# A change to a kernel

A Trainium2 kernel in raw Bass. Each change is traced through the code before it is run; then its result is given, and at the end why.

## The inputs

From the reference program:

~~~python
kernel_name = 'mk_sandwich_d2_jaxref_r8_e8e8c6'
~~~

The reference program's inputs, by name, type and shape:

~~~text
L0_attn_x: float32 [4, 512, 256]
L0_attn_W_in: float32 [1156, 256]
L0_attn_conv_w: float32 [640, 4]
L0_attn_conv_b: float32 [640]
L0_attn_A_log: float32 [4]
L0_attn_dt_bias: float32 [4]
L0_attn_D: float32 [4]
L0_attn_W_out: float32 [256, 512]
L0_ffn_W1: float32 [1024, 256]
L0_ffn_W2: float32 [256, 1024]
L0_ffn_W3: float32 [1024, 256]
L1_attn_memory: float32 [256, 128]
L1_attn_Wq: float32 [1024, 256]
L1_attn_Wk: float32 [1024, 128]
L1_attn_Wv: float32 [1024, 128]
L1_attn_Wo: float32 [256, 1024]
L1_attn_log_beta: float32 [8]
L1_attn_g_state: float32 [256]
L1_attn_b_state: float32 [256]
L1_attn_g_mem: float32 [128]
L1_attn_b_mem: float32 [128]
L1_ffn_ln1_w: float32 [256]
L1_ffn_ln2_w: float32 [256]
L1_ffn_kv_d_w: float32 [256, 64]
L1_ffn_q_d_w: float32 [256, 64]
L1_ffn_k_u_w: float32 [64, 128]
L1_ffn_v_u_w: float32 [64, 256]
L1_ffn_q_u_w: float32 [64, 128]
L1_ffn_rope_k_w: float32 [256, 128]
L1_ffn_rope_q_w: float32 [64, 128]
L1_ffn_o_w: float32 [256, 256]
L1_ffn_sh_gate: float32 [256, 128]
L1_ffn_sh_up: float32 [256, 128]
L1_ffn_sh_down: float32 [128, 256]
L1_ffn_r_gate: float32 [7, 256, 128]
L1_ffn_r_up: float32 [7, 256, 128]
L1_ffn_r_down: float32 [7, 128, 256]
L1_ffn_router_w: float32 [256, 7]
L1_ffn_router_b: float32 [7]
~~~

## The kernel

This version passes the check below. Parts that the changes do not touch are left out, as marked.

~~~python
from contextlib import ExitStack
import numpy as np
import concourse.bass as bass
from concourse import mybir
F32 = mybir.dt.float32
BF16 = mybir.dt.bfloat16
ALU = mybir.AluOpType
ACT = mybir.ActivationFunctionType
AX = mybir.AxisListType
P = 128
B, S, D = 4, 512, 256
TPB = S // P
TILES = B * TPB
# ... lines 14 to 24 left out
NHA, HDA, LAT = 16, 16, 64
NG = 4
NEXP, NR, INTER = 8, 7, 128
EPS = 1e-5
EPS_SSM = 1.1920929e-07
MASKED = -1e30
VEC = {}
_at = 0
for _name, _n in (("dt_bias", NH0), ("A_log", NH0), ("skip", NH0), ("conv_w", CJ * DCONV), ("conv_b", CJ),
                  ("log_beta", NHM), ("g_state", KD), ("b_state", KD), ("g_mem", 1), ("b_mem", 1),
                  ("ln1_w", KD), ("ln2_w", KD), ("router_b", NR)):
    VEC[_name] = (_at, _at + _n)
    _at += _n
NVEC = _at
def at(i, per, n):
    return i * per + n
def norm_stats(dve, src, stats, mv):
# ... lines 42 to 60 stand in the diff
            pool.memset(T["eps"][:], EPS)
            pool.memset(T["eps_ssm"][:], EPS_SSM)
def load_experts_block(nc, T, dram):
    with nc.Block() as block:
        @block.sync
# ... lines 66 to 72 stand in the diff
        def sb(name, shape, dt=F32):
            return ctx.enter_context(nc.sbuf_tensor(name, shape, dt))
        def sem(name):
            return ctx.enter_context(nc.semaphore(name))
        bank = [ctx.enter_context(nc.psum_tensor(f"m_bank{i}", [P, 512], F32)) for i in range(8)]
        stats = sb("m_stats", [P, TPB, 6])
        mv = sb("m_mv", [P, TPB, 2])
        var_eps = sb("m_var_eps", [P, TPB])
        rstd = sb("m_rstd", [P, TPB])
        xn = sb("m_xn", [P, TPB, D])
        xnT = sb("m_xnT", [P, KD, S])
        conv_in = sb("m_conv_in", [P, CJ, S + DCONV - 1])
        conv = sb("m_conv", [P, CJ, S])
        zs = sb("m_zs", [P, TPB, DI])
        neg_a = sb("m_neg_a", [P, NH0])
        dt_raw = sb("m_dt_raw", [P, TPB, NH0])
        nabs = sb("m_nabs", [P, TPB * NH0])
# ... lines 90 to 126 left out
        mv_ready, rstd_ready, xn_ready = sem("m_mv_ready"), sem("m_rstd_ready"), sem("m_xn_ready")
        xnT_in_psum, xnT_ready = sem("m_xnT_in_psum"), sem("m_xnT_ready")
        proj_done, conv_in_ready, conv_ready, silu_ready = (sem("m_" + n) for n in (
            "proj_done", "conv_in_ready", "conv_ready", "silu_ready"))
        dt_done, z_done, z_ready = sem("m_dt_done"), sem("m_z_done"), sem("m_z_ready")
        a_ready, nabs_ready, expn_ready, dA_ready = (sem("m_" + n) for n in (
            "a_ready", "nabs_ready", "expn_ready", "dA_ready"))
        xt_in_psum, xt_ready, bc_in_psum, cb_ready, cs_done, seg_ready, exp_ready = (sem("m_" + n) for n in (
            "xt_in_psum", "xt_ready", "bc_in_psum", "cb_ready", "cs_done", "seg_ready", "exp_ready"))
        xd_ready, xds_ready, W_ready, y_done, st_done, state_ready, yv_ready = (sem("m_" + n) for n in (
            "xd_ready", "xds_ready", "W_ready", "y_done", "st_done", "state_ready", "yv_ready"))
        ms_ready, rms_ready, yz_ready, yzT_in_psum, yzT_ready, o_done, omv_ready, ors_ready, x_ready = (
            sem("m_" + n) for n in ("ms_ready", "rms_ready", "yz_ready", "yzT_in_psum", "yzT_ready", "o_done",
                                    "omv_ready", "ors_ready", "x_ready"))
        block = ctx.enter_context(nc.Block())
        def tap(j, k):
            n = P if j < NH0 else DS
# ... lines 144 to 157 stand in the diff
                for t in range(TPB):
                    last = dve.bn_aggr(mv[:, t, :], stats[:, t, :])
                last.then_inc(mv_ready, 1)
            def normed_rows(b):
                dve.wait_ge(rstd_ready, at(b, 1, 1))
                for t in range(TPB):
                    last = dve.tensor_scalar(xn[:, t, :], X[:, b * TPB + t, :], mv[:, t, 0:1], rstd[:, t:t + 1],
                                             ALU.subtract, ALU.mult)
                last.then_inc(xn_ready, 1)
            def steps_and_conv(b):
                dve.memset(state[:], 0.0)
                dve.wait_ge(dt_done, at(b, 1, 1))
                dve.tensor_tensor(dt_raw[:], bank[0][:, 0:TPB * NH0].rearrange("p (t h) -> p t h", h=NH0),
                                  col("dt_bias").unsqueeze(1).to_broadcast([P, TPB, NH0]), ALU.add)
                dve.drain()
                raw = dt_raw[:].rearrange("p t h -> p (t h)")
                dve.scalar_tensor_tensor(nabs[:], raw, -1.0, raw, ALU.mult, ALU.min).then_inc(nabs_ready, 1)
# ... lines 175 to 193 left out
                dve.tensor_tensor(dA[:].rearrange("p (t h) -> p t h", h=NH0), dt[:],
                                  neg_a[:].unsqueeze(1).to_broadcast([P, TPB, NH0]), ALU.mult)
# ... lines 196 to 206 left out
            def chunks(b, more):
                def chunk_sums(t):
# ... lines 209 to 213 left out
                    dve.tensor_tensor(CBm[:], bank[3][:, P:2 * P], tri[:], ALU.mult).then_inc(cb_ready, 1)
                    dve.wait_ge(cs_done, c)
                    dve.tensor_tensor(diag[:], cs, ident[:].unsqueeze(1).to_broadcast([P, NH0, P]), ALU.mult)
                    dve.drain()
                    dve.tensor_reduce(cs_k[:], diag[:], AX.X, ALU.add)
# ... lines 219 to 246 left out
                def chunk_out(t):
# ... lines 248 to 250 left out
                    dve.tensor_tensor(X[:, b * TPB + t, :], X[:, b * TPB + t, :], onorm[:], ALU.add).then_inc(x_ready, 1)
# ... lines 252 to 254 left out
                for t in range(TPB):
                    chunk_state(t)
                    if t + 1 < TPB:
                        chunk_weights(t + 1)
                    if t + 2 < TPB:
                        chunk_sums(t + 2)
                    if t:
                        chunk_stats(t - 1)
                    if more and t == TPB - 1:
                        row_stats(b + 1)
                    chunk_gate(t)
                    if t:
                        chunk_out(t - 1)
                if more:
                    normed_rows(b + 1)
                chunk_stats(TPB - 1)
                chunk_out(TPB - 1)
                if more:
# ... lines 273 to 278 stand in the diff
            chunks(B - 1, False)
# ... lines 280 to 286 stand in the diff
                pool.drain()
                pool.tensor_tensor(rstd[:], var_eps[:], T["half_neg"][:, 0:TPB], ALU.pow).then_inc(rstd_ready, 1)
            def chunks(b, more):
                pool.wait_ge(dA_ready, at(b, 1, 1))
                four = lambda ap: ap.rearrange("p (h q) -> p h q", h=NH0)
                def chunk_inputs(t, between=None):
                    c = at(b, TPB, t + 1)
                    x4 = four(xt[:, t % 2, :])
                    pool.wait_ge(xt_ready, c)
                    if t >= 2:
                        pool.wait_ge(st_done, at(b, TPB, t - 1))
                        pool.wait_ge(yv_ready, at(b, TPB, t - 1))
                    pool.tensor_tensor(four(xd[:, t % 2, :]), x4, heads(dt[:, t, :]), ALU.mult).then_inc(xd_ready, 1)
                    pool.tensor_tensor(four(skip[:, t % 2, :]), x4, heads(skip_h), ALU.mult)
                    if between is not None:
                        out_rstd(between)
                    pool.wait_ge(exp_ready, c)
                    pool.tensor_tensor(dst[:], el[:], dt[:, t, :], ALU.mult)
# ... lines 305 to 309 left out
                    pool.wait_ge(omv_ready, at(b, TPB, t + 1))
                    pool.tensor_tensor(ove[:], omv[:, 1:2], T["eps"][:, 0:1], ALU.add)
                    pool.drain()
                    pool.tensor_tensor(ors[:], ove[:], T["half_neg"][:, 0:1], ALU.pow).then_inc(ors_ready, 1)
                chunk_inputs(0)
                chunk_inputs(1)
                for t in range(TPB):
                    pool.wait_ge(ms_ready, at(b, TPB, t + 1))
                    pool.tensor_tensor(ms_eps[:], ms[:], T["eps_ssm"][:, 0:1], ALU.add)
                    pool.drain()
                    pool.tensor_tensor(rms[:], ms_eps[:], T["half_neg"][:, 0:1], ALU.pow).then_inc(rms_ready, 1)
                    before = t - 1 if t else None
                    if t + 2 < TPB:
                        chunk_inputs(t + 2, before)
                    elif t:
                        out_rstd(before)
                if more:
# ... lines 327 to 333 stand in the diff
                o = to[:].rearrange("p (g two h) d -> p g two (h d)", two=2, h=span)
                pool.tensor_tensor(o[:, :, 0, :], a[:, :, 0, :], a[:, :, 1, :], ALU.add)
                pool.tensor_tensor(o[:, :, 1, :], a[:, :, 0, :], a[:, :, 1, :], ALU.subtract)
                pool.drain()
                src, to, span = to, src, 2 * span
            with pool.Fori(0, B - 1) as b:
                chunks(b, True)
# ... lines 341 to 347 stand in the diff
                for k in range(KD):
                    last = act.activation(xnT[:, k, :], bank[k][:], ACT.Copy)
                last.then_inc(xnT_ready, 1)
            def conv_and_gates(b):
                act.wait_ge(nabs_ready, at(b, 1, 1))
                act.activation(expn[:], nabs[:], ACT.Exp).then_inc(expn_ready, 1)
                for j in range(CJ):
                    n = P if j < NH0 else DS
                    act.wait_ge(proj_done, at(b, CJ, j + 1))
                    act.activation(conv_in[0:n, j, DCONV - 1:], bank[2 + j][0:n, :], ACT.Copy)
                    act.activation(conv[0:n, j, :], bank[2 + j][0:n, :], ACT.Identity, scale=tap(j, DCONV - 1),
                                   bias=vec[0:n, VEC["conv_b"][0] + j:VEC["conv_b"][0] + j + 1]).then_inc(conv_in_ready, 1)
                for t in range(TPB):
                    act.wait_ge(z_done, at(b, TPB, t + 1))
                    act.activation(zs[:, t, :], bank[1 + t][:], ACT.Silu).then_inc(z_ready, 1)
                for j in range(CJ):
                    n = P if j < NH0 else DS
# ... lines 365 to 388 left out
                chunk_inputs(0)
                chunk_inputs(1)
                for t in range(TPB):
                    act.wait_ge(yv_ready, at(b, TPB, t + 1))
                    act.activation(ysq[:], yv[:], ACT.Square, scale=float(DI) ** -0.5, accum_out=ms[:]).then_inc(ms_ready, 1)
                    if t:
                        chunk_columns(t - 1)
                    if t + 2 < TPB:
                        chunk_inputs(t + 2)
                chunk_columns(TPB - 1)
                if more:
                    columns(b + 1)
                    conv_and_gates(b + 1)
            columns(0)
            conv_and_gates(0)
            with act.Fori(0, B - 1) as b:
                chunks(b, True)
# ... lines 406 to 412 stand in the diff
                    for t in range(TPB):
                        last = pe.transpose(bank[k][:, t * P:(t + 1) * P], xn[:, t, k * P:(k + 1) * P], ident[:])
                last.then_inc(xnT_in_psum, 1)
            def projections(b, first):
                pe.wait_ge(xnT_ready, at(b, 1, 1))
                for t in range(TPB):
                    for k in range(KD):
                        last = pe.matmul(bank[0][:, t * NH0:(t + 1) * NH0], xnT[:, k, t * P:(t + 1) * P],
                                         w_in[:, k, WIN - NH0:WIN], start=k == 0, stop=k == KD - 1)
                last.then_inc(dt_done, 1)
                for j in range(CJ):
                    n = P if j < NH0 else DS
                    c0 = DI + j * P if j < NH0 else 2 * DI + (j - NH0) * DS
                    if not first and 2 + j in last_reader:
                        pe.wait_ge(last_reader[2 + j], at(b, TPB, 0))
                    for k in range(KD):
                        last = pe.matmul(bank[2 + j][0:n, :], w_in[:, k, c0:c0 + n], xnT[:, k, :], start=k == 0,
                                         stop=k == KD - 1)
                    last.then_inc(proj_done, 1)
                for t in range(TPB):
                    if t:
                        pe.wait_ge(conv_in_ready, at(b, CJ, t))
                    for k in range(KD):
                        last = pe.matmul(bank[1 + t][:], xnT[:, k, t * P:(t + 1) * P], w_in[:, k, 0:DI], start=k == 0,
                                         stop=k == KD - 1)
                    last.then_inc(z_done, 1)
            def chunks(b, more):
                def chunk_front(t):
                    cols = slice(t * P, (t + 1) * P)
# ... lines 442 to 446 left out
                    for h in range(NH0):
                        last = pe.transpose(bank[2][:, h * P:(h + 1) * P], conv[:, h, cols], ident[:])
                    last.then_inc(xt_in_psum, 1)
                    pe.transpose(bank[3][:, 0:DS], conv[0:DS, NH0, cols], ident[0:DS, 0:DS])
                    pe.matmul(bank[3][:, P:2 * P], conv[0:DS, NH0, cols], conv[0:DS, NH0 + 1, cols], start=True,
                              stop=True).then_inc(bc_in_psum, 1)
                    for h in range(NH0):
                        last = pe.matmul(bank[t % 2][:, h * P:(h + 1) * P], dA_rep[:, t * NH0 + h, :], tri[:],
# ... lines 455 to 469 left out
                def chunk_columns(t):
# ... lines 471 to 473 left out
                    for n in range(DI // P):
                        last = pe.transpose(bank[6][:, n * P:(n + 1) * P], yz[:, n * P:(n + 1) * P], ident[:])
                    last.then_inc(yzT_in_psum, 1)
                def chunk_out(t):
# ... lines 478 to 480 left out
                    for n in range(DI // P):
                        last = pe.matmul(bank[7][:, 0:D], yzT[:, n, :], w_out[:, n, :], start=n == 0,
# ... lines 483 to 485 left out
                pe.wait_ge(z_ready, at(b, TPB, TPB))
                pe.wait_ge(dA_ready, at(b, 1, 1))
                chunk_front(0)
                chunk_front(1)
                for t in range(TPB):
                    chunk_scan(t)
                    if t:
                        chunk_columns(t - 1)
                    if t + 2 < TPB:
                        chunk_front(t + 2)
                    if t:
                        chunk_out(t - 1)
                chunk_columns(TPB - 1)
                if more:
                    columns(b + 1)
                chunk_out(TPB - 1)
                if more:
# ... lines 503 to 508 stand in the diff
            chunks(B - 1, False)
def ffn_block(nc, T):
    X, ident, w1, w3, fly, had = (T[n] for n in ("X", "ident", "w1", "w3", "fly", "had"))
    with ExitStack() as ctx:
        def sb(name, shape, dt=F32):
            return ctx.enter_context(nc.sbuf_tensor(name, shape, dt))
        def sem(name):
            return ctx.enter_context(nc.semaphore(name))
        bank = [ctx.enter_context(nc.psum_tensor(f"f_bank{i}", [P, 512], F32)) for i in range(8)]
        stats = sb("f_stats", [P, TPB, 6])
        mv = sb("f_mv", [P, TPB, 2])
        var_eps = sb("f_var_eps", [P, TPB])
        rstd = sb("f_rstd", [P, TPB])
        xn = sb("f_xn", [P, TPB, D])
        xnT = sb("f_xnT", [P, KD, S])
        w2h = sb("f_w2h", [P, HT, D])
        act_gate = sb("f_act_gate", [P, 2, S])
# ... lines 526 to 532 left out
        mv_ready, rstd_ready, xn_ready = sem("f_mv_ready"), sem("f_rstd_ready"), sem("f_xn_ready")
# ... lines 534 to 538 left out
        block = ctx.enter_context(nc.Block())
        @block.gpsimd
        def _(pool):
            def row_rstd(g):
                pool.wait_ge(mv_ready, at(g, 1, 1))
                pool.tensor_tensor(var_eps[:], mv[:, :, 1], T["eps"][:, 0:TPB], ALU.add)
                pool.drain()
                pool.tensor_tensor(rstd[:], var_eps[:], T["half_neg"][:, 0:TPB], ALU.pow).then_inc(rstd_ready, 1)
            def group(g, final):
                if not final:
                    row_rstd(g + 1)
                for t in range(TPB):
                    pool.wait_ge(omv_ready, at(g, TPB, t + 1))
                    pool.tensor_tensor(ove[:, t:t + 1], omv[:, t, 1:2], T["eps"][:, 0:1], ALU.add)
                    pool.drain()
                    pool.tensor_tensor(ors[:, t:t + 1], ove[:, t:t + 1], T["half_neg"][:, 0:1],
                                       ALU.pow).then_inc(ors_ready, 1)
            row_rstd(0)
            with pool.Fori(0, B - 1) as g:
                group(g, False)
            group(B - 1, True)
        def normalise(dve, g):
            for t in range(TPB):
                dve.bn_stats(stats[:, t, :], X[:, g * TPB + t, :])
# ... lines 563 to 567 left out
            for t in range(TPB):
                last = dve.tensor_scalar(xn[:, t, :], X[:, g * TPB + t, :], mv[:, t, 0:1], rstd[:, t:t + 1],
                                         ALU.subtract, ALU.mult)
            last.then_inc(xn_ready, 1)
        @block.vector
        def _(dve):
            def group(g, final):
                for j in range(HT):
                    dve.wait_ge(up_done, at(g, HT, j + 1))
                    dve.wait_ge(gate_ready, at(g, HT, j + 1))
                    dve.tensor_tensor(hidden[:, j, :], bank[UP + j % 2][:], act_gate[:, j % 2, :],
                                      ALU.mult).then_inc(hidden_ready, 1)
                if not final:
                    normalise(dve, g + 1)
                for t in range(TPB):
                    dve.wait_ge(o_done, at(g, TPB, t + 1))
                    out = bank[OUT + t % 2][:, 0:D]
                    norm_stats(dve, out, ostats[:], omv[:, t, :]).then_inc(omv_ready, 1)
                    dve.wait_ge(ors_ready, at(g, TPB, t + 1))
                    dve.tensor_scalar(onorm[:, t % 2, :], out, omv[:, t, 0:1], ors[:, t:t + 1], ALU.subtract, ALU.mult)
                    dve.drain()
                    dve.tensor_tensor(X[:, g * TPB + t, :], X[:, g * TPB + t, :], onorm[:, t % 2, :],
                                      ALU.add).then_inc(x_ready, 1)
            normalise(dve, 0)
            with dve.Fori(0, B - 1) as g:
                group(g, False)
            group(B - 1, True)
        @block.scalar
        def _(act):
            def rows_out():
                for k in range(KD):
                    last = act.activation(xnT[:, k, :], bank[ROWS + k][:], ACT.Copy)
                last.then_inc(xnT_ready, 1)
            def group(g, final):
                for j in range(HT):
                    act.wait_ge(gate_done, at(g, HT, j + 1))
                    if j >= 2:
                        act.wait_ge(hidden_ready, at(g, HT, j - 1))
                    act.activation(act_gate[:, j % 2, :], bank[GATE + j % 2][:], ACT.Silu).then_inc(gate_ready, 1)
                if not final:
                    act.wait_ge(xnT_in_psum, at(g, 1, 2))
                    rows_out()
            for j in range(HT // 2):
                act.wait_ge(had_done, j + 1)
                act.activation(w2h[:, 2 * j:2 * j + 2, :], bank[j][:], ACT.Copy,
                               scale=float(HID) ** -0.5).then_inc(w2h_ready, 1)
            act.wait_ge(xnT_in_psum, 1)
            rows_out()
            with act.Fori(0, B - 1) as g:
                group(g, False)
            group(B - 1, True)
        @block.tensor
        def _(pe):
            def transposes(g):
                pe.wait_ge(xn_ready, at(g, 1, 1))
                for k in range(KD):
                    for t in range(TPB):
                        last = pe.transpose(bank[ROWS + k][:, t * P:(t + 1) * P], xn[:, t, k * P:(k + 1) * P], ident[:])
                last.then_inc(xnT_in_psum, 1)
            def group(g, final):
                pe.wait_ge(xnT_ready, at(g, 1, 1))
                for j in range(HT):
                    hs = slice(j * P, (j + 1) * P)
# ... lines 631 to 653 left out
            with pe.Fori(0, B - 1) as g:
                group(g, False)
            group(B - 1, True)
def memory_weights_block(nc, T):
    memory, wq, wk, wv, wo, ident, vec, G1, G2, G3 = (T[n] for n in (
        "memory", "wq", "wk", "wv", "wo", "ident", "vec", "G1", "G2", "G3"))
    col = lambda name: vec[:, VEC[name][0]:VEC[name][1]]
    with ExitStack() as ctx:
        def sb(name, shape, dt=F32):
            return ctx.enter_context(nc.sbuf_tensor(name, shape, dt))
        def sem(name):
            return ctx.enter_context(nc.semaphore(name))
# ... lines 666 to 680 left out
        block = ctx.enter_context(nc.Block())
        @block.vector
        def _(dve):
            dve.wait_ge(T["s_mem"], 16 * len(LOAD_MEM))
            for r in range(KN):
                dve.bn_stats(stats[:, r, :], memory[:, r, :])
            dve.drain()
            for r in range(KN):
                last = dve.bn_aggr(mv[:, r, :], stats[:, r, :])
            last.then_inc(mv_ready, 1)
            dve.wait_ge(rstd_ready, 1)
            for r in range(KN):
                last = dve.tensor_scalar(mn[:, r, :], memory[:, r, :], mv[:, r, 0:1], rstd[:, r:r + 1], ALU.subtract,
                                         ALU.mult)
            last.then_inc(mn_ready, 1)
            dve.wait_ge(beta_ready, 1)
            dve.tensor_scalar(beta[:], beta[:], 0.5, None, ALU.mult).then_inc(half_beta, 1)
            for j in range(NHM // 2):
                dve.wait_ge(kv_done, 2 * j + 2)
                dve.tensor_copy(VT[:, 2 * j:2 * j + 2, :], bank[2 * j + 1][:]).then_inc(vt_ready, 1)
            for n, (G, h) in enumerate(products):
                if n % 2:
                    dve.wait_ge(g_done, n + 1)
                    dve.tensor_copy(G[:, h, :, :], bank[n % 8][:]).then_inc(dve_out, 1)
        @block.gpsimd
        def _(pool):
            pool.wait_ge(mv_ready, 1)
            pool.tensor_tensor(var_eps[:], mv[:, :, 1], T["eps"][:, 0:KN], ALU.add)
            pool.drain()
            pool.tensor_tensor(rstd[:], var_eps[:], T["half_neg"][:, 0:KN], ALU.pow).then_inc(rstd_ready, 1)
            for t in range(TPB):
                pool.memset(T["V"][:, t, :, :], 0.0)
            for name in ("QP", "QA"):
                pool.memset(T[name][:], 0.0)
        @block.scalar
        def _(act):
            act.activation(beta[:], col("log_beta"), ACT.Exp).then_inc(beta_ready, 1)
            act.wait_ge(mnT_in_psum, 1)
            act.activation(mnT[:], bank[0][:, 0:NMEM], ACT.Identity, scale=col("g_mem"),
                           bias=col("b_mem")).then_inc(mnT_ready, 1)
            act.wait_ge(half_beta, 1)
            for j in range(NHM // 2):
                act.wait_ge(kv_done, 2 * j + 1)
                for i in range(2):
                    last = act.activation(KT[:, 2 * j + i, :], bank[2 * j][:, i * NMEM:(i + 1) * NMEM], ACT.Copy,
                                          scale=beta[:, 2 * j + i:2 * j + i + 1])
                last.then_inc(kt_ready, 1)
            for n, (G, h) in enumerate(products):
                if n % 2 == 0:
                    act.wait_ge(g_done, n + 1)
                    act.activation(G[:, h, :, :], bank[n % 8][:], ACT.Copy).then_inc(act_out, 1)
        @block.tensor
        def _(pe):
            pe.wait_ge(mn_ready, 1)
            for r in range(KN):
                last = pe.transpose(bank[0][:, r * P:(r + 1) * P], mn[:, r, :], ident[:])
            last.then_inc(mnT_in_psum, 1)
            pe.wait_ge(mnT_ready, 1)
            for j in range(NHM // 2):
                for w, b in ((wk, 2 * j), (wv, 2 * j + 1)):
                    for i in range(2):
                        h = 2 * j + i
                        last = pe.matmul(bank[b][:, i * NMEM:(i + 1) * NMEM], w[:, h * P:(h + 1) * P], mnT[:],
                                         start=True, stop=True)
                    last.then_inc(kv_done, 1)
            pe.wait_ge(kt_ready, NHM // 2)
            pe.wait_ge(vt_ready, NHM // 2)
            for n, (G, h) in enumerate(products):
                if n >= 8:
                    pe.wait_ge(dve_out if n % 2 else act_out, (n - 8) // 2 + 1)
                for piece in range(2):
                    lhs = (wq if G is G1 else VT)[:, h, piece * P:(piece + 1) * P]
                    rhs = wo[:, h, :] if G is G3 else KT[:, h, :]
                    last = pe.matmul(bank[n % 8][:, piece * NMEM:(piece + 1) * NMEM], lhs, rhs, start=True, stop=True)
                last.then_inc(g_done, 1)
# ... lines 756 to 780 left out
class Turn:
    def __init__(self, order, i, stages):
        self.order, self.i, self.stages = order, i, stages
    def events(self, kinds):
        for _, stage, kind, j, s, k in self.order:
            if kind in kinds:
                yield stage, kind, j, s, k
    def count(self, stage, kinds, key, of_kind):
        total = before = 0
        for _, st, *rest in self.order:
# ... lines 791 to 796 left out
def memory_block(nc, T):
    X, ident, vec, G1, G2, G3 = (T[n] for n in ("X", "ident", "vec", "G1", "G2", "G3"))
    col = lambda name, k: vec[:, VEC[name][0] + k:VEC[name][0] + k + 1]
    order = memory_schedule()
    with ExitStack() as ctx:
        def sb(name, shape, dt=F32):
            return ctx.enter_context(nc.sbuf_tensor(name, shape, dt))
        def sem(name):
            return ctx.enter_context(nc.semaphore(name))
# ... lines 806 to 835 left out
        block = ctx.enter_context(nc.Block())
# ... lines 837 to 840 left out
        def wait(eng, turn, stage, name, kind, j, s, k=0, back=0, head=None):
# ... lines 842 to 844 left out
            if isinstance(value, int) and value <= 0:
# ... lines 846 to 861 left out
        @block.vector
        def _(dve):
            def emit(turn, tile, stage, kind, j, s, k):
                hs = slice(HPS * j, HPS * (j + 1))
                if kind == "stats":
                    norm_stats(dve, X[:, tile, :], stats[:], mv[:]).then_inc(S_["stats"], 1)
                elif kind == "xn":
                    wait(dve, turn, stage, "rstd", "rstd", 0, 0)
                    dve.tensor_scalar(xn[:], X[:, tile, :], mv[:, 0:1], rstd[:, 0:1], ALU.subtract,
                                      ALU.mult).then_inc(S_["xn"], 1)
                elif kind == "max":
                    wait(dve, turn, stage, "scores", "scores", j, s)
                    dve.tensor_reduce(neg_max[:, hs], scores[:, hs, :], AX.X, ALU.max, negate=True).then_inc(S_["max"], 1)
# ... lines 875 to 891 left out
                elif kind == "out_norm":
# ... lines 893 to 895 left out
                    dve.tensor_tensor(X[:, tile, :], X[:, tile, :], onorm[:], ALU.add).then_inc(S_["out_norm"], 1)
            kinds = ("stats", "xn", "max", "square", "weights", "out_stats", "out_norm")
            turns(dve, kinds, emit, {n: n for n in kinds})
        @block.gpsimd
        def _(pool):
            pool.memset(one[:], 1.0)
            pool.memset(one_eps[:], 1.0 + EPS)
            pool.memset(eps_sq[:], EPS * EPS)
            pool.drain()
            def emit(turn, tile, stage, kind, j, s, k):
                hs = slice(HPS * j, HPS * (j + 1))
                if kind == "rstd":
                    wait(pool, turn, stage, "stats", "stats", 0, 0)
                    pool.tensor_tensor(var2[:], mv[:, 1:2], one_eps[:], ALU.mult)
                    pool.drain()
                    pool.tensor_tensor(var2[:], var2[:], eps_sq[:], ALU.add)
                    pool.drain()
                    pool.tensor_tensor(rstd[:], var2[:], T["half_neg"][:, 0:1], ALU.pow).then_inc(S_["rstd"], 1)
                elif kind == "start":
                    wait(pool, turn, stage, "max", "max", j, s)
                    pool.tensor_tensor(neg_tau[:, hs], neg_max[:, hs], one[:, hs], ALU.add).then_inc(S_["start"], 1)
                elif kind == "newton":
                    wait(pool, turn, stage, "square", "square", j, s, k)
                    pool.tensor_tensor(diff[:, hs], s2[:, hs], inv[:, hs], ALU.mult)
                    pool.drain()
                    pool.tensor_tensor(diff[:, hs], neg_tau[:, hs], diff[:, hs], ALU.subtract)
                    wait(pool, turn, stage, "root", "root", j, s, k)
                    pool.tensor_tensor(root[:, hs], root[:, hs], inv[:, hs], ALU.mult)
                    pool.drain()
                    pool.tensor_tensor(neg_tau[:, hs], diff[:, hs], root[:, hs], ALU.add).then_inc(S_["newton"], 1)
                elif kind == "out_rstd":
                    wait(pool, turn, stage, "out_stats", "out_stats", 0, 0)
                    pool.tensor_tensor(ove[:], omv[:, 1:2], T["eps"][:, 0:1], ALU.add)
                    pool.drain()
                    pool.tensor_tensor(ors[:], ove[:], T["half_neg"][:, 0:1], ALU.pow).then_inc(S_["out_rstd"], 1)
            kinds = ("rstd", "start", "newton", "out_rstd")
            turns(pool, kinds, emit, {n: n for n in kinds})
        @block.scalar
        def _(act):
            def emit(turn, tile, stage, kind, j, s, k):
                hs = slice(HPS * j, HPS * (j + 1))
                if kind == "xnT":
                    wait(act, turn, stage, "xn_transpose", "xn_transpose", 0, 0)
                    for n in range(KD):
                        last = act.activation(xnT[:, n, :], bank[:, ROWS, n * P:(n + 1) * P], ACT.Identity,
                                              scale=col("g_state", n), bias=col("b_state", n))
                    last.then_inc(S_["xnT"], 1)
                elif kind == "clip":
                    if k:
                        wait(act, turn, stage, "newton", "newton", j, s, k - 1)
                    else:
                        wait(act, turn, stage, "start", "start", j, s)
                    for n in range(HPS):
                        h = HPS * j + n
                        act.activation(u[:, h, :], scores[:, h, :], ACT.Relu,
                                       bias=neg_tau[:, h:h + 1], accum_out=s1[:, h:h + 1]).then_inc(S_["clip"], 1)
                elif kind == "root":
                    wait(act, turn, stage, "square", "square", j, s, k)
                    act.activation(root[:, hs], s2[:, hs], ACT.Sqrt).then_inc(S_["root"], 1)
                elif kind == "wT":
                    wait(act, turn, stage, "w_transpose", "w_transpose", j, s)
                    for n in range(HPS // 2):
                        h = HPS * j + 2 * n
                        last = act.activation(wT[:, h:h + 2, :, :], bank[:, t_bank(j) + n, :], ACT.Square)
                    last.then_inc(S_["wT"], 1)
            kinds = ("xnT", "clip", "root", "wT")
            turns(act, kinds, emit, {n: n for n in kinds})
        @block.tensor
        def _(pe):
            def emit(turn, tile, stage, kind, j, s, k):
                if kind == "xn_transpose":
                    wait(pe, turn, stage, "xn", "xn", 0, 0)
                    for n in range(KD):
                        last = pe.transpose(bank[:, ROWS, n * P:(n + 1) * P], xn[:, n * P:(n + 1) * P], ident[:])
# ... lines 970 to 982 left out
                elif kind == "w_transpose":
                    for n in range(HPS * KN):
# ... lines 985 to 987 left out
                        last = pe.transpose(bank[:, t_bank(j) + n // 4, n % 4 * P:(n % 4 + 1) * P], u[:, h, piece * P:(piece + 1) * P],
                                            ident[:])
# ... lines 990 to 1001 left out
def experts_block(nc, T, out):
    X, ident, vec = T["X"], T["ident"], T["vec"]
    kvq_d, k_pe, q_pe, q_rot, rk_pe, rk_rot = (T[n] for n in ("kvq_d", "k_pe", "q_pe", "q_rot", "rk_pe", "rk_rot"))
    cos_t, sin_t, v_u, o_w = (T[n] for n in ("cos_t", "sin_t", "v_u", "o_w"))
    router, before = T["router"], T["before"]
    gate, up, down = T["gate"], T["up"], T["down"]
    col = lambda name, k: vec[:, VEC[name][0] + k:VEC[name][0] + k + 1]
# ... lines 1009 to 1020 left out
    with ExitStack() as ctx:
        def sb(name, shape, dt=F32):
            return ctx.enter_context(nc.sbuf_tensor(name, shape, dt))
        def sem(name):
            return ctx.enter_context(nc.semaphore(name))
# ... lines 1026 to 1074 left out
        block = ctx.enter_context(nc.Block())
        def keys(kb):
            return (TPB - kb) * P
        def turns(eng, front, body):
            front(0)
            with eng.Fori(0, B - 1) as b:
                body(b, True)
            body(B - 1, False)
        @block.vector
        def _(dve):
# ... lines 1085 to 1088 left out
            dve.wait_ge(T["s_moe"], 16 * len(LOAD_MOE))
            dve.tensor_copy(ident_b[:], ident[:])
            dve.tensor_copy(mask_q[:], T["mask_q"][:])
            dve.tensor_copy(mask_k[:], T["mask_k"][:]).then_inc(R["setup"], 1)
            def row_stats(b):
                for t in range(TPB):
                    dve.bn_stats(stats[:, t, :], X[:, b * TPB + t, :])
# ... lines 1096 to 1099 left out
            def rms_rows(b):
                dve.wait_ge(R["rms"], at(b, 1, 1))
                for t in range(TPB):
                    last = dve.tensor_scalar(xr[:, t, :], X[:, b * TPB + t, :], mv[:, t, 0:1], rms[:, t:t + 1],
                                             ALU.subtract, ALU.mult)
                last.then_inc(R["xr"], 1)
            def normed_rows(b):
                for t in range(TPB):
                    dve.tensor_scalar(x0[:, t, :], X[:, b * TPB + t, :], mv[:, t, 0:1], rstd[:, t:t + 1], ALU.subtract,
# ... lines 1109 to 1121 left out
            def take_max(b, g, m):
                i, pair = PIECES[m]
                dve.wait_ge(R["piece"], at(b, NG * NP, g * NP + m + 1))
                dve.tensor_reduce(NM[:, i, 2 * pair:2 * pair + 2, HDA], banks[:, 2 * pair:2 * pair + 2, 0:(i + 1) * P],
                                  AX.X, ALU.max, negate=True).then_inc(R["max"], 1)
            def augment(b, g):
                dve.wait_ge(R["nm_done"], at(b, NG, g + 1))
                for j in range(4):
                    if g:
                        dve.wait_ge(R["fill"], at(b, NG * NF, (g - 1) * NF + LAST_FILL[j]))
                    hp = slice(SLOT * j, SLOT * (j + 1))
# ... lines 1133 to 1153 left out
            def route(b):
                dve.wait_ge(R["logits_done"], at(b, 1, 1))
                rb = vec[:, VEC["router_b"][0]:VEC["router_b"][1]]
# ... lines 1157 to 1173 left out
                dve.tensor_reduce(rank[:], above[:], AX.X, ALU.add)
# ... lines 1175 to 1177 left out
                dve.tensor_reduce(wsum[:], w[:], AX.X, ALU.add)
# ... lines 1179 to 1192 left out
            def body(b, more):
# ... lines 1194 to 1247 left out
                for t in range(TPB):
                    last = dve.tensor_tensor(X[:, b * TPB + t, :], X[:, b * TPB + t, :], h_rows[:, t, :], ALU.add)
                last.then_inc(R["x_out"], 1)
            turns(dve, front, body)
        @block.sync
        def _(sp):
            x_dram = out.rearrange("b (t p) d -> p b t d", p=P)
            for b in range(B):
                sp.wait_ge(R["x_out"], b + 1)
                sp.dma_start(x_dram[:, b], X[:, b * TPB:(b + 1) * TPB, :]).then_inc(T["s_out"], 16)
        @block.gpsimd
        def _(pool):
# ... lines 1260 to 1297 left out
        @block.scalar
        def _(act):
# ... lines 1300 to 1307 left out
            def values(b):
                if isinstance(b, int) and b == 0:
# ... lines 1310 to 1324 left out
            def pad_queries(b, g):
# ... lines 1326 to 1329 left out
                for j in range(4):
                    hp = slice(SLOT * j, SLOT * (j + 1))
                    last = act.activation(QP[hp, j, :], QT[hp, g, :], ACT.Copy)
                last.then_inc(R["qp"], 1)
            def weights(b, f):
# ... lines 1335 to 1337 left out
                width = sum(keys(kb) for _, kb, _ in FILLS[f % NF])
# ... lines 1339 to 1384 left out
        @block.tensor
        def _(pe):
            pe.wait_ge(T["s_moe"], 16 * len(LOAD_MOE))
            pe.wait_ge(T["s_exp"], 16 * len(LOAD_EXP))
            pe.wait_ge(R["setup"], 1)
            def to_columns():
                for k in range(KD):
                    for t in range(TPB):
                        last = pe.transpose(bank[2 + k][:, t * P:(t + 1) * P], xr[:, t, k * P:(k + 1) * P], ident[:])
# ... lines 1394 to 1411 left out
            def keys_or_queries(b, n):
                gs = slice(n // 2 * P, (n // 2 + 1) * P)
# ... lines 1414 to 1428 left out
            def piece(b, g, m):
# ... lines 1430 to 1434 left out
                queries = slice(i * P, (i + 1) * P)
# ... lines 1436 to 1441 left out
            def max_to_rows(b, g):
# ... lines 1443 to 1445 left out
                for i in range(TPB):
                    last = pe.transpose(bank[ROWS][:, i * P:(i + 1) * P], NM[:, i, :, :], ident[:])
# ... lines 1448 to 1471 left out
            def values_to_rows(b, g):
# ... lines 1473 to 1477 left out
                for i in range(TPB):
                    last = pe.transpose(bank[ROWS][:, i * P:(i + 1) * P], OT[:, i * P:(i + 1) * P], ident[:])
# ... lines 1480 to 1502 left out
            def body(b, more):
# ... lines 1504 to 1524 left out
                for n in range(2):
                    for t in (2 * n, 2 * n + 1):
                        for k in range(KD):
                            c0 = (t % 2 * KD + k) * P
                            last = pe.transpose(bank[n][:, c0:c0 + P], AO[:, t, k * P:(k + 1) * P], ident[:])
# ... lines 1530 to 1554 left out
                    pe.wait_ge(R["v"], at(b + 1, 2, 2))
                for e in range(NEXP):
                    if e >= 2:
                        pe.wait_ge(R["hidden"], at(b, NEXP, e - 1))
                    for k in range(KD):
                        last = pe.matmul(bank[e % 2], gate[:, e, k, :], hT[:, k, :], start=k == 0, stop=k == KD - 1)
                    last.then_inc(R["gate_done"], 1)
                    for k in range(KD):
                        last = pe.matmul(bank[2 + e % 2], up[:, e, k, :], hT[:, k, :], start=k == 0, stop=k == KD - 1)
                    last.then_inc(R["up_done"], 1)
                    if e == 0:
                        pe.wait_ge(R["logits"], at(b, 1, 1))
                    else:
                        expert_down(b, e - 1)
                    if more and e + 2 < 2 * NG:
                        keys_or_queries(b + 1, e + 2)
                expert_down(b, NEXP - 1)
                if more:
# ... lines 1573 to 1579 stand in the diff
            "router", "before", "mask_q", "mask_k")
LOAD_EXP = ("gate", "up", "down")
def program(nc, dram, shapes, out, upto=4):
    T = {}
    def place(ctx, names):
# ... lines 1585 to 1591 stand in the diff
            T[name] = keep.enter_context(nc.sbuf_tensor(name, [P, 2 * NHM], F32))
        place(keep, ("vec", "ident", "tri") + LOAD_MOE + LOAD_MEM)
# ... lines 1594 to 1602 stand in the diff
        for name, shape in (("V", [P, TPB, NHA, P]), ("QP", [P, 4, S]), ("QA", [P, 4, S])):
            T[name] = keep.enter_context(nc.sbuf_tensor(name, shape, F32))
        load_experts_block(nc, T, dram)
        if upto >= 3:
            with ExitStack() as memory:
                for name, pieces in (("G1", KD), ("G2", KN), ("G3", KN)):
                    T[name] = memory.enter_context(nc.sbuf_tensor(name, [P, NHM, pieces, NMEM], F32))
                memory_weights_block(nc, T)
                memory_block(nc, T)
        if upto >= 4:
            experts_block(nc, T, out)
        with nc.Block() as block:
            @block.sync
            def _(sp):
                if upto < 4:
                    for b in range(B):
                        sp.dma_start(out.rearrange("b (t p) d -> p b t d", p=P)[:, b],
                                     T["X"][:, b * TPB:(b + 1) * TPB, :]).then_inc(T["s_out"], 16)
                sp.wait_ge(T["s_out"], 16 * B)
                sp.wait_ge(T["s_mem"], 16 * len(LOAD_MEM))
                sp.wait_ge(T["s_moe"], 16 * len(LOAD_MOE))
                sp.wait_ge(T["s_exp"], 16 * len(LOAD_EXP))
def rows(a, parts=P):
    return np.ascontiguousarray(a.reshape(-1, parts, a.shape[-1]).transpose(1, 0, 2))
def shape_constants():
    f = np.float32
    ident = np.eye(P, dtype=f)
    tri = np.triu(np.ones((P, P), f))
    had = np.array([[1.0]], f)
    while had.shape[0] < P:
        had = np.block([[had, had], [had, -had]]).astype(f)
# ... lines 1634 to 1647 left out
    before = np.zeros((P, NR, NEXP), f)
# ... lines 1649 to 1651 left out
    return {"ident": ident, "tri": tri, "had": had, "cos_t": cos_t, "sin_t": sin_t,
            "before": before, "mask_q": mask_q, "mask_k": np.ascontiguousarray(mask_q.T)}
def lay_out(i):
# ... lines 1655 to 1658 left out
    vec = np.zeros((P, NVEC), np.float32)
    def put(name, a):
        vec[0:a.shape[0], VEC[name][0]:VEC[name][1]] = a
# ... lines 1662 to 1666 left out
    for j in range(CJ):
        c0, n = (j * P, P) if j < NH0 else (DI + (j - NH0) * DS, DS)
        vec[0:n, VEC["conv_w"][0] + j * DCONV:VEC["conv_w"][0] + (j + 1) * DCONV] = cw[c0:c0 + n]
        vec[0:n, VEC["conv_b"][0] + j] = cb[c0:c0 + n]
# ... lines 1671 to 1675 left out
    out["vec"] = vec
    out["w_in"] = rows(g("L0_attn_W_in").T)
    out["w_out"] = rows(g("L0_attn_W_out").T)
# ... lines 1679 to 1717 left out
def kernel(**inputs):
# ... lines 1719 to 1721 left out
    arrays, dram, shapes = {}, {}, {}
    for name, a in lay_out(inputs).items():
# ... lines 1724 to 1726 left out
        dram[name] = nc.dram_tensor(f"in_{name}", a.shape, mybir.dt.from_np(a.dtype), kind="ExternalInput").ap()
    out = nc.dram_tensor("out_x", (B, S, D), F32, kind="ExternalOutput").ap()
    program(nc, dram, shapes, out, UPTO)
    got = _run(nc, [arrays], core_ids=[0])
    return got.results[0]["out_x"]
~~~

## The check

Each version is built for the chip and then run in the instruction-level simulator with its race detector on. The run must end, and the outputs must be finite and agree with the reference within bounds. A version can fail by a data race, a semaphore race, a deadlock, NaN or inf, wrong values, a read of memory that it has not written, or a refusal by the build. The simulator fills memory that was never written with NaN and refuses most reads of bytes that still belong to an earlier tile. The race detector takes semaphore waits and drains, with what follows from them, as order. Queue order serves between TensorE's matmuls and transposes, except in the row-tile case below; on another engine it does not order a compute instruction's write after an earlier compute instruction's read, whatever the distance. It also counts as data races, when nothing orders them, two engines on one PSUM bank and 32-partition quadrant, reads included; two matmuls from different row tiles of one tiling mode into one bank and quadrant; and two Pool instructions in which different Q7 cores both read or both write the same 16 partitions, the cores being counted from each operand's start partition. A wait on an engine's compute instruction covers its earlier compute instructions. Most reads of SBUF or PSUM bytes last written under another tensor's name are refused, padding included.

## Change 1, to the kernel above

~~~diff
--- before.py
+++ after.py
@@ -42,19 +42,8 @@
     dve.bn_stats(stats, src)
     dve.drain()
     return dve.bn_aggr(mv, stats)
-def load_block(nc, T, dram):
+def load_block(nc, T):
     with nc.Block() as block:
-        @block.sync
-        def _(sp):
-            sp.dma_start(T["X"][:], dram["x"]).then_inc(T["s_x"], 16)
-            for name in LOAD_SSM:
-                sp.dma_start(T[name][:], dram[name]).then_inc(T["s_ssm"], 16)
-            for name in LOAD_FFN:
-                sp.dma_start(T[name][:], dram[name]).then_inc(T["s_ffn"], 16)
-            for name in LOAD_MEM:
-                sp.dma_start(T[name][:], dram[name]).then_inc(T["s_mem"], 16)
-            for name in LOAD_MOE:
-                sp.dma_start(T[name][:], dram[name]).then_inc(T["s_moe"], 16)
         @block.gpsimd
         def _(pool):
             pool.memset(T["half_neg"][:], -0.5)
@@ -66,7 +55,7 @@
         def _(sp):
             for name in LOAD_EXP:
                 sp.dma_start(T[name][:], dram[name]).then_inc(T["s_exp"], 16)
-def ssm_block(nc, T):
+def ssm_block(nc, T, dram):
     X, ident, tri, vec, w_in, w_out = (T[n] for n in ("X", "ident", "tri", "vec", "w_in", "w_out"))
     col = lambda name: vec[:, VEC[name][0]:VEC[name][1]]
     with ExitStack() as ctx:
@@ -144,14 +133,29 @@
             return vec[0:n, VEC["conv_w"][0] + j * DCONV + k:VEC["conv_w"][0] + j * DCONV + k + 1]
         def heads(ap):
             return ap.unsqueeze(2).to_broadcast([ap.shape[0], NH0, P])
+        @block.sync
+        def _(sp):
+            def rows_of(b):
+                ts = slice(b * TPB, (b + 1) * TPB)
+                sp.dma_start(X[:, ts, :], dram["x"][:, ts, :]).then_inc(T["s_x"], 16)
+            rows_of(0)
+            for name in LOAD_SMALL:
+                sp.dma_start(T[name][:], dram[name]).then_inc(T["s_small"], 16)
+            for name in LOAD_SSM:
+                sp.dma_start(T[name][:], dram[name]).then_inc(T["s_ssm"], 16)
+            for b in range(1, B):
+                rows_of(b)
+            for name in LOAD_FFN:
+                sp.dma_start(T[name][:], dram[name]).then_inc(T["s_ffn"], 16)
+            for name in LOAD_MEM:
+                sp.dma_start(T[name][:], dram[name]).then_inc(T["s_mem"], 16)
+            for name in LOAD_MOE:
+                sp.dma_start(T[name][:], dram[name]).then_inc(T["s_moe"], 16)
         @block.vector
         def _(dve):
             dve.memset(conv_in[:, :, 0:DCONV - 1], 0.0)
-            dve.wait_ge(T["s_x"], 16)
-            dve.wait_ge(T["s_ssm"], 16 * len(LOAD_SSM))
-            dve.wait_ge(a_ready, 1)
-            dve.tensor_scalar(neg_a[:], neg_a[:], -1.0, None, ALU.mult)
             def row_stats(b):
+                dve.wait_ge(T["s_x"], 16 if isinstance(b, int) and b == 0 else 16 * B)
                 for t in range(TPB):
                     dve.bn_stats(stats[:, t, :], X[:, b * TPB + t, :])
                 dve.drain()
@@ -273,6 +277,9 @@
                     steps_and_conv(b + 1)
             row_stats(0)
             normed_rows(0)
+            dve.wait_ge(T["s_small"], 16 * len(LOAD_SMALL))
+            dve.wait_ge(a_ready, 1)
+            dve.tensor_scalar(neg_a[:], neg_a[:], -1.0, None, ALU.mult)
             steps_and_conv(0)
             with dve.Fori(0, B - 1) as b:
                 chunks(b, True)
@@ -280,7 +287,6 @@
         @block.gpsimd
         def _(pool):
             skip_h = col("skip")
-            pool.wait_ge(T["s_ssm"], 16 * len(LOAD_SSM))
             def row_rstd(b):
                 pool.wait_ge(mv_ready, at(b, 1, 1))
                 pool.tensor_tensor(var_eps[:], mv[:, :, 1], T["eps"][:, 0:TPB], ALU.add)
@@ -327,7 +333,9 @@
                     row_rstd(b + 1)
                 out_rstd(TPB - 1)
             row_rstd(0)
+            pool.wait_ge(T["s_small"], 16 * len(LOAD_SMALL))
             pool.wait_ge(T["s_ffn"], 16 * len(LOAD_FFN))
+            pool.wait_ge(xn_ready, 1)
             src, to, span = T["w2"], T["fly"], 1
             while span < HT:
                 a = src[:].rearrange("p (g two h) d -> p g two (h d)", two=2, h=span)
@@ -341,7 +349,7 @@
             chunks(B - 1, False)
         @block.scalar
         def _(act):
-            act.wait_ge(T["s_ssm"], 16 * len(LOAD_SSM))
+            act.wait_ge(T["s_small"], 16 * len(LOAD_SMALL))
             act.activation(neg_a[:], col("A_log"), ACT.Exp).then_inc(a_ready, 1)
             def columns(b):
                 act.wait_ge(xnT_in_psum, at(b, 1, 1))
@@ -406,7 +414,7 @@
             chunks(B - 1, False)
         @block.tensor
         def _(pe):
-            pe.wait_ge(T["s_ssm"], 16 * len(LOAD_SSM))
+            pe.wait_ge(T["s_small"], 16 * len(LOAD_SMALL))
             def columns(b):
                 pe.wait_ge(xn_ready, at(b, 1, 1))
                 for k in range(KD):
@@ -503,6 +511,7 @@
                     projections(b + 1, False)
             last_reader = {2: xt_ready, 3: cb_ready, 5: state_ready, 7: x_ready}
             columns(0)
+            pe.wait_ge(T["s_ssm"], 16 * len(LOAD_SSM))
             projections(0, True)
             with pe.Fori(0, B - 1) as b:
                 chunks(b, True)
@@ -1573,7 +1582,8 @@
                     first_max(b + 1)
                     pe.wait_ge(R["acc"], at(b, NEXP * 2, NEXP * 2))
             turns(pe, front, body)
-LOAD_SSM = ("vec", "ident", "tri", "w_in", "w_out")
+LOAD_SMALL = ("vec", "ident", "tri")
+LOAD_SSM = ("w_in", "w_out")
 LOAD_FFN = ("w1", "w3", "w2", "had")
 LOAD_MEM = ("memory", "wq", "wk", "wv", "wo")
 LOAD_MOE = ("kvq_d", "k_pe", "q_pe", "q_rot", "rk_pe", "rk_rot", "cos_t", "sin_t", "v_u", "o_w",
@@ -1585,7 +1595,7 @@
         for name in names:
             T[name] = ctx.enter_context(nc.sbuf_tensor(name, list(shapes[name]), F32))
     with ExitStack() as keep:
-        for name in ("s_x", "s_ssm", "s_ffn", "s_mem", "s_moe", "s_exp", "s_out"):
+        for name in ("s_x", "s_small", "s_ssm", "s_ffn", "s_mem", "s_moe", "s_exp", "s_out"):
             T[name] = keep.enter_context(nc.semaphore(name))
         T["X"] = keep.enter_context(nc.sbuf_tensor("X", [P, TILES, D], F32))
         for name in ("half_neg", "eps", "eps_ssm"):
@@ -1594,9 +1604,9 @@
         with ExitStack() as layer0:
             place(layer0, ("w_in", "w_out") + LOAD_FFN)
             T["fly"] = layer0.enter_context(nc.sbuf_tensor("fly", [P, HT, D], F32))
-            load_block(nc, T, dram)
+            load_block(nc, T)
             if upto >= 1:
-                ssm_block(nc, T)
+                ssm_block(nc, T, dram)
             if upto >= 2:
                 ffn_block(nc, T)
         place(keep, LOAD_EXP)
~~~

### Trace

1. The diff in order.
- `load_block` loses its sync part, so only Pool memsets remain.
- `ssm_block` takes `dram`.
- A sync part inside the SSM block loads X in four DMAs on `s_x`, with `LOAD_SMALL` on `s_small` and `LOAD_SSM` on `s_ssm` after the first of them, and the rest as before.
- DVE drops its `s_x`, `s_ssm` and `a_ready` waits. `row_stats` gains a wait on `s_x` of 16 or `16 * B`.
- The `neg_a` negation moves after `normed_rows(0)`, behind `s_small` and `a_ready`.
- Pool drops `s_ssm`, and waits on `s_small`, `s_ffn` and `xn_ready` after `row_rstd(0)`.
- ACT waits on `s_small`. PE waits on `s_small`, then on `s_ssm` before `projections(0, True)`.
- The name tuples are split, and `s_small` is created.

2. Names and writers. `LOAD_SMALL` is vec, ident, tri, placed by `place(keep, ("vec", "ident", "tri") + ...)`. `LOAD_SSM` is w_in, w_out, placed in `layer0`. Every tensor still has one DMA under its own name, and no tensor grows. The SBUF total does not change.

3. PE operands. `columns(0)` reads `xn` and `ident`; it follows `pe.wait_ge(T["s_small"], 16 * len(LOAD_SMALL))`, value 48, which is all three DMAs. Does any matmul touch `w_in` early? `projections(0, True)` is the first and follows the `s_ssm` wait of 32, both DMAs. `w_out` is read in `chunk_out`, later still. Closed by those waits.

4. ACT and `neg_a`. ACT waits for 48, reads `A_log` from `vec`, writes `neg_a` and increments `a_ready`. DVE waits for `a_ready` 1, then negates in place. The printed reader is the `dA` multiply in `steps_and_conv`. Is a same-engine read after write open there? The `dve.drain()` after the `dt_raw` add stands between. `dt_bias` is read after DVE's own wait for 48. Closed.

5. Deadlock at start-up. DVE `row_stats(0)` needs X only and raises `mv_ready` to 1. Pool `row_rstd(0)` needs that, plus memsets of the earlier block, and raises `rstd_ready` to 1. DVE `normed_rows(0)` then raises `xn_ready` to 1. Pool's new `pool.wait_ge(xn_ready, 1)` comes after its own `row_rstd(0)`, so it is met. ACT's `a_ready` depends only on `s_small`. The sync queue waits on nothing. No cycle appears.

6. Pool's butterfly reads `w2` after the `s_ffn` wait of 64, all four DMAs. `skip_h` is only an access pattern when built; the read in `chunk_inputs` follows `s_small`. Those places close.

7. Later batches. In the Fori, `row_stats(b + 1)` has a loop expression and waits for `16 * 4 = 64`. That is the total of all four X DMAs, so rows of batches 1 to 3 have landed whichever order they finish in. DVE writes X tiles 0 to 3 through `chunk_out` in the first trip, while DMAs 1 to 3 write tiles 4 to 15; the regions are disjoint. Closed.

8. Batch 0. The writer is `sp.dma_start(X[:, ts, :], dram["x"][:, ts, :]).then_inc(T["s_x"], 16)` with `ts` 0:4. After it the queue issues three small loads, w_in and w_out, then `rows_of(1)`, `rows_of(2)`, `rows_of(3)`, each adding 16 to the same `s_x`. The printed sync code has no wait between any of these. The reader is `dve.wait_ge(T["s_x"], 16 if isinstance(b, int) and b == 0 else 16 * B)`, so 16 for `row_stats(0)`.

9. Which increments can meet the value 16? The candidates are four groups of 16, total 64. Does the position of `rows_of(0)` at the head of the queue fix the order? The Trainium skill's page "DMA: Bandwidth & Descriptors" states that completion is not FIFO per issuing engine, and that with two DMAs in flight on one semaphore, early engine completions of the later one can fill the count before the earlier has landed. The five DMAs between make it unlikely in time, yet they carry other semaphores and the sync queue waits on none of them before `rows_of(1)` is issued. Nothing makes `rows_of(1)` depend on `rows_of(0)` being complete.

10. Could DVE's wait precede the later issues and so order them? The sync engine does not wait on DVE, so DMAs 1 to 3 can be issued and complete before DVE reaches its wait. The 16 can then be supplied by `rows_of(1)`, or by a mixture. The suspicion stands: the wait does not name one increment.

11. The old code had one X DMA on `s_x` and waited for 16, its full total. The other load waits printed take full totals: 48, 32, 64 and the `len(...)` multiples. `s_out` is also shared by four DMAs, but its one wait is for `16 * B`. Only the new partial wait differs.

12. Consequence. A wait that different increments can satisfy is a semaphore race. The same gap leaves `bn_stats` on `X[:, 0..3, :]` unordered with the first DMA, a data race as its result. The root is the ambiguous semaphore, and it is present on every schedule because the ordering is missing from the program itself. Values would probably still be right where DMAs finish in order, so a wrong result is the less likely first sign. Forecast: the check reports a semaphore race on `s_x` at `row_stats(0)`.

Verdict before the run: it fails with a semaphore race (chance of passing: 6 in 100).

### Result

The version failed with a semaphore race.

~~~text
SemaphoreRace: DVE (I-106) waits for semaphore $100 s_x >= 16, which can be met by SP (I-70) (incremented it to 16) and also by SP (I-78) (incremented it to 64): on hardware the wait may pass after either.
~~~

## Trying a fix

Step 9 found it. SP's I-70 is `rows_of(0)`, reaching 16; SP's I-78, three small and two SSM loads and two row loads later, is `rows_of(3)`, reaching 64. DVE's I-106 waits for 16. Batch 0 needs its own semaphore.

~~~diff
--- before.py
+++ after.py
@@ -138,5 +138,5 @@
             def rows_of(b):
                 ts = slice(b * TPB, (b + 1) * TPB)
-                sp.dma_start(X[:, ts, :], dram["x"][:, ts, :]).then_inc(T["s_x"], 16)
+                sp.dma_start(X[:, ts, :], dram["x"][:, ts, :]).then_inc(T["s_x" if b else "s_x0"], 16)
             rows_of(0)
             for name in LOAD_SMALL:
@@ -156,5 +156,8 @@
             dve.memset(conv_in[:, :, 0:DCONV - 1], 0.0)
             def row_stats(b):
-                dve.wait_ge(T["s_x"], 16 if isinstance(b, int) and b == 0 else 16 * B)
+                if isinstance(b, int) and b == 0:
+                    dve.wait_ge(T["s_x0"], 16)
+                else:
+                    dve.wait_ge(T["s_x"], 16 * (B - 1))
                 for t in range(TPB):
                     dve.bn_stats(stats[:, t, :], X[:, b * TPB + t, :])
@@ -1596,5 +1599,5 @@
             T[name] = ctx.enter_context(nc.sbuf_tensor(name, list(shapes[name]), F32))
     with ExitStack() as keep:
-        for name in ("s_x", "s_small", "s_ssm", "s_ffn", "s_mem", "s_moe", "s_exp", "s_out"):
+        for name in ("s_x0", "s_x", "s_small", "s_ssm", "s_ffn", "s_mem", "s_moe", "s_exp", "s_out"):
             T[name] = keep.enter_context(nc.semaphore(name))
         T["X"] = keep.enter_context(nc.sbuf_tensor("X", [P, TILES, D], F32))
~~~

Only `rows_of(0)` now raises `s_x0`, so its 16 has one source. The other three DMAs total 48 on `s_x`, exactly what later batches await; 64 would never arrive. One semaphore is added and no SBUF space. The other printed load waits use full totals. The remaining risk is a left-out use of `s_x` or a second fault hidden behind this early stop, which seems small. Chance of passing: 89 in 100.

The patched version passed the check.

The run confirms that a separate `s_x0` for batch 0 removes the race and that the check finds no other fault behind it; the patched version was not run on a chip. It is a cure: 16 on `s_x0` and `16 * (B - 1)`, 48, on `s_x` are each the full total. No wait is added on the sync queue, so the change's early start of batch 0 is kept, for one more semaphore.

## Why change 1 failed

The rule comes from the message: a wait that a second increment can also satisfy orders neither, unless that increment is ordered after the wait or after the increments that the wait counts. The Trainium skill's page on DMA supports it, since an early completion of a later DMA can fill a shared count before an earlier one has landed. Before the change, one X DMA raised `s_x` and the wait took its total. On a chip, `bn_stats` could read rows of X that have not landed; the page records stale reads of this kind on trn2, though this kernel was not run there.

The trace in hindsight. Steps 8 to 10 decided the case, and they hold. The recounts hold too: 48 for `s_small`, 32 for `s_ssm`, 64 for `s_ffn`, and 64 for `s_x` in the failing version. One sentence of step 2 is false: "Every tensor still has one DMA under its own name" does not hold for X, which step 1 itself counts as four DMAs, and that split is where the fault lies. The result settles the doubt of step 9, whether being first in the queue protects batch 0: it does not. The data race on X named in step 12 has the same root, and the patched version does not have it. The new start-up order of steps 3 to 6 is kept in the patched version, and its pass bears out their closures.

To carry over. Where several DMAs share a semaphore, check every wait for less than the full total: a later DMA's increments can meet it, however early the first one was queued, unless they are ordered after that wait or after the increments that it counts.
